# A change to a kernel

A Trainium2 kernel in raw Bass. Each change is traced through the code before it is run; then its result is given, and at the end why.

## The inputs

From the reference program:

~~~python
kernel_name = 'mk_prb_d1_jaxref_r4_ea2a1b'
~~~

The reference program's inputs, by name, type and shape:

~~~text
L0_attn_u: float32 [1, 2048, 1024]
L0_attn_Lambda_ri: float32 [64, 2]
L0_attn_p_ri: float32 [64, 2]
L0_attn_q_ri: float32 [64, 2]
L0_attn_Vc_ri: float32 [64, 64, 2]
L0_attn_Ct_ri: float32 [1, 64, 2]
L0_attn_Bp: float32 [64, 1]
L0_attn_D: float32 [1]
L0_attn_log_step: float32 [1]
L0_ffn_gate_Wq: int32 [2752, 512]
L0_ffn_up_Wq: int32 [2752, 512]
L0_ffn_down_Wq: int32 [1024, 1376]
L0_ffn_gate_scale: float32 [2752, 16]
L0_ffn_gate_zero: float32 [2752, 16]
L0_ffn_up_scale: float32 [2752, 16]
L0_ffn_up_zero: float32 [2752, 16]
L0_ffn_down_scale: float32 [1024, 43]
L0_ffn_down_zero: float32 [1024, 43]
~~~

## The kernel

This version passes the check below. Parts that the changes do not touch are left out, as marked.

~~~python
import numpy as np
import concourse.bass as bass
from concourse import mybir
from contextlib import ExitStack
S, H, I, NS = 2048, 1024, 2752, 64
P = 128
SB = 512
GROUP = 64
NG = 10
NT = 21
TAIL = 96
TB = 64
KH = 4
KC = 11
NU = 44
L = H
M8 = L // P
EPS = 1e-5
XS_LOG = 8
XS, WS, HS = 2.0 ** XS_LOG, 2.0 ** 10, 2.0 ** -2
A11, A12, S2, S1, S3, S4, A22 = range(7)
B11, B21, T2, T1, T3, B22, T4 = range(7)
BANK = (0, 1, 0, 2, 0, 2, 0)
OPENS = (True, True, False, True, False, False, False)
TURN = (0, 3, 2, 1, 4, 5, 6)
TURN_POS = {j: i for i, j in enumerate(TURN)}
W_ORDER = (B11, B21, B22, T1, T3, T2, T4)
D_ORDER = (B11, B21, B22, T1, T4, T3, T2)
W_POS = {j: i for i, j in enumerate(W_ORDER)}
D_POS = {j: i for i, j in enumerate(D_ORDER)}
T_ORDER = (T1, T3, T2, T4)
T_POS = {j: i for i, j in enumerate(T_ORDER)}
E_ORDER = (A11, S3)
L_ORDER = (A12, A22, S1, S2, S4)
E_POS = {j: i for i, j in enumerate(E_ORDER)}
L_POS = {j: i for i, j in enumerate(L_ORDER)}
H_PLACE = {A11: (0, 0), S3: (0, 0), S2: (0, 0), S1: (0, 1), A12: (1, 0), S4: (1, 0), A22: (1, 1)}
W_PLACE = {B11: (0, 0), T1: (0, 0), B21: (0, 1), T4: (0, 1), T3: (1, 0), B22: (1, 1), T2: (1, 1)}
def unit(t, p):
    if t < 2:
        return 2 * p + t
    if t == 20:
        return 43 if p else 40
    if t == 21:
        return 41 + p
    return 4 * (t // 2) + 2 * (t % 2) + p
def products_before(n):
    return 7 * n if n <= 41 else 7 * 41 + 2 * (n - 41) + (5 if n > 43 else 0)
def full(n):
    return n if n <= 40 else 41
def full_before(n):
    return n - 1 if n <= 40 else 40
PHASE_A = products_before(NU)
def split_step(n, i):
    return 2 * (n - 3) + i
def half_steps(t):
    if t % 7 == 5:
        return [(t // 7 + 1, 0)] if t // 7 + 1 <= NG else []
    if t % 7 == 0:
        return [(t // 7, 1)] if t // 7 <= NG else []
    return []
# ... lines 62 to 76 left out
SLABS = _slabs()
SLAB = {s: m for m, s in enumerate(SLABS)}
NIBBLES = [sum(s[0] != "tail" for s in SLABS[:m + 1]) for m in range(len(SLABS))]
def slab_gate(t):
    return SLAB["gate", t]
def slab_up(t):
    return SLAB["up", t]
def down_slab(g, kh, half):
    return SLAB["down", g, half] if g < NG else SLAB["tail", kh, half]
def slab_arrived(m):
    return sum(64 if s[:2] == ("tail", 0) else 32 for s in SLABS[m % 2:m + 1:2])
def split_place(g, j):
    return 7 * g + D_POS[j]
def sum_place(g, j):
    return 4 * g + T_POS[j]
SPLITS = 7 * (NG + 1)
def conv_pieces(sp_, i):
    if sp_ == 0:
        return [] if i < 3 else [10, 11] if i == 13 else [i - 3]
    return [12 * sp_ + i - 2] if i >= 2 else []
def s4_plus_int4_swiglu(nc, x_d, raw_gate, raw_up, raw_v, raw_down, raw_tail,
# ... lines 98 to 101 left out
    ALU, ACT, AX = mybir.AluOpType, mybir.ActivationFunctionType, mybir.AxisListType
    ctx = ExitStack()
    with ctx:
        def sem(name):
            return ctx.enter_context(nc.semaphore(name))
        BASE, END = 1152, 229344
        ctx.enter_context(nc.sbuf_tensor("arena", [P, (END - BASE) // 4 - 8], f32))
        size = {f32: 4, i32: 4, f16: 2}
        def at(name, shape, dt, place):
            n = size[dt]
            for d in shape[1:]:
                n *= d
            assert place % 32 == 0 and place + n <= END - BASE, (name, place, n)
            return nc.alloc_sbuf_tensor_at(name, shape, dt, offset=BASE + place)
# ... lines 116 to 149 left out
        def small(name, shape, dt=f32):
            n = size[dt]
            for d in shape[1:]:
                n *= d
            t = at(name, shape, dt, place[0])
            place[0] += (n + 31) // 32 * 32
            return t
# ... lines 157 to 183 left out
        px = [ctx.enter_context(nc.psum_tensor(f"px{i}", [P, SB], f32)) for i in range(2)]
        py = [ctx.enter_context(nc.psum_tensor(f"py{i}", [P, SB], f32)) for i in range(2)]
        pz = [ctx.enter_context(nc.psum_tensor(f"pz{i}", [P, SB], f32)) for i in range(2)]
        pv = [ctx.enter_context(nc.psum_tensor(f"pv{i}", [P, SB], f32)) for i in range(2)]
        banks = (px, py, pz)
        kpad = nc.dram_tensor("kpad", [2, P + L // 2], f32, kind="Internal").ap()
        h_d = nc.dram_tensor("h_d", [8, 7, P, KC, 2 * P], f16, kind="Internal").ap()
        w_d = nc.dram_tensor("w_d", [7, P, KC, 2 * SB], f16, kind="Internal").ap()
        xc_d = nc.dram_tensor("xc_d", [2, 2, P, 2, 2, KH, SB], f16, kind="Internal").ap()
# ... lines 193 to 198 left out
        dhi_done, dlo_done, dsum_done = (sem(n) for n in ("dhi_done", "dlo_done", "dsum_done"))
        prod_done, snap_done, u1_done, sil_done, u2_done, hf_done = \
            (sem(n) for n in ("prod_done", "snap_done", "u1_done", "sil_done", "u2_done", "hf_done"))
        ehi_done, elo_done, lhi_done, llo_done, hs3_done, hsum_done, hzero_done = \
            (sem(n) for n in ("ehi_done", "elo_done", "lhi_done", "llo_done", "hs3_done", "hsum_done", "hzero_done"))
# ... lines 204 to 219 left out
        def w_place_of(j):
            mat, kh = W_PLACE[j]
            return wf[:, 0, mat, :, kh * 256:(kh + 1) * 256]
        def w_dest(t, j, part):
            return wo[t % 2][:, j, part, :].rearrange("p (a w) -> p a w", a=2)
        def v_source(j):
            return wf[:, 0, 1, :, 0:256] if j == 2 else wf[:, 0, 0, :, j * 256:(j + 1) * 256]
        def d_place_of(g, j):
            half_, kh = W_PLACE[j]
            return wf[:, 1, half_, kh, :]
        def d_dest(q):
            return ds[q % 3][:, :, :]
        def h_place_of(p, j):
            t, b = H_PLACE[j]
            return hf[p][:, t, b, :].rearrange("p (i s) -> p i s", i=4)
        def x_dest(q, j, part):
            return xo[q // 4][:, j, part, :, (q % 4) * P:(q % 4 + 1) * P]
        def head_bank(n):
            return (pv[0], pv[1], px[1], py[1], pz[1])[n % 5] if n < 28 else pv[n % 2]
        def head_bank_free(n):
            if n < 5:
                return 0
            if n < 28:
                return n - 4
            return max(n - 1, 28 if n < 30 else 0)
        HT = {A11: (0, 0), A12: (0, 1), A22: (1, 1)}
        SUM_ORDER = (S1, S3, S2, S4)
        def x_tiles(q):
            return x_first[q] if q < 4 else x_second[q % 2]
        def x_sum(q, i):
            return sum_first[q % 3][:, i, :] if q < 4 else sum_second[i][:, :]
        def u_views(i, part):
            v = xc[i][:, :, part, :, :].rearrange("p a k s -> p a (k s)")
            return v[:, :, 0:2 * P], v[:, :, 2 * P:4 * P]
        def u_dest(i, part):
            return us[i][:, part, :, :].rearrange("p k s -> p (k s)").rearrange("p (a w) -> p a w", a=2)
        block = ctx.enter_context(nc.Block())
        @block.sync
        def _(sp):
            def load_x(q):
                b = 8 * (q // 4) + q % 4
                if q >= 6:
                    sp.wait_ge(xt_done, 7 * (q - 1))
                s = (0, 1, 2, 3, 4, 5, 4, 5)[q]
                for h in range(2):
                    sp.dma_start(x_tiles(q)[:, h, :], x_d[(b + 4 * h) * P:(b + 4 * h + 1) * P, :]).then_inc(x_in[s], 16)
            def load_slab(m, words, scales):
                slot = m % 2
                if m >= 2:
                    sp.wait_ge(deq_done, m - 1)
                sp.dma_start(raw[:, slot, :], words).then_inc(slab_in[slot], 16)
                sp.dma_start(sz[:, slot, :, :].rearrange("p z w -> p (z w)"),
                             scales[:, None, :].broadcast_to((4, 32, 1024))).then_inc(slab_in[slot], 16)
# ... lines 273 to 298 left out
            def down_step(n, i):
                t = split_step(n, i)
                for g, h in half_steps(t):
                    load(down_slab(g, 0, h) + 2)
                    if g == NG:
                        load(down_slab(g, 1, h) + 2)
                if 1 <= t <= SPLITS:
                    store_w((t - 1) // 7, D_ORDER[(t - 1) % 7])
            def store_h(g, p, j):
                if j in E_POS:
                    sp.wait_ge(elo_done, 2 * (2 * g + p) + E_POS[j] + 1)
                else:
                    sp.wait_ge(llo_done, 5 * (2 * g + p) + L_POS[j] + 1)
                sp.dma_start(h_d[4 * p:4 * p + 4, j, :, g, :].rearrange("i p w -> p i w"),
                             hs[:, j, :, :, :].rearrange("p i a s -> p i (a s)")).then_inc(hs_out[j], 16)
            def store_w(g, j):
                q = split_place(g, j)
                sp.wait_ge(dlo_done, q + 1)
                sp.dma_start(w_d[j, :, g, :], d_dest(q).rearrange("p a w -> p (a w)"))\
                    .then_inc(ds_out[q % 3], 16)
            def store_xc(p, blk, kh, j):
                sp.dma_start(xc_d[p, blk, :, kh, :, :, :].rearrange("p a k s -> p (a k s)"),
                             xo[p][:, j, :, :, :].rearrange("p a k s -> p (a k s)")).then_inc(xc_out, 16)
            def load_angle(n):
                m = n - 8
                if m > 0:
                    sp.wait_ge(resolvent_done, m)
                sp.dma_start(angle[:, :, :], angle_d[m:m + 1].broadcast_to((P, 2, P))).then_inc(angle_in, 16)
# ... lines 327 to 351 left out
            for p in range(2):
                for blk, kh, j in ((0, 0, A11), (0, 1, A12), (1, 0, S1), (1, 1, A22)):
                    store_xc(p, blk, kh, j)
            load(slab_gate(2) + 2)
            down_step(2, 0)
            store_h(0, 0, A11)
            store_h(0, 0, S3)
            down_step(2, 1)
            for j in L_ORDER:
                store_h(0, 0, j)
            load(slab_up(2) + 2)
# ... lines 363 to 366 left out
            for g in range(1, NG):
# ... lines 368 to 371 left out
                if g > 1:
                    for j in (S1, S2, S4):
                        store_h(g - 1, 0, j)
                down_step(n, 0)
                store_h(g - 1, 1, A12)
                store_h(g - 1, 1, A22)
                load(slab_up(2 * g + 1) + 2)
                down_step(n, 1)
                if 2 <= g <= 3:
                    load_angle(4 * g + 1)
                store_h(g - 1, 1, S1)
                down_step(n + 1, 0)
                store_h(g - 1, 1, S2)
                store_h(g, 0, A11)
                down_step(n + 1, 1)
                store_h(g - 1, 1, S4)
                store_h(g, 0, S3)
                if 2 <= g <= 3:
                    load_angle(4 * g + 2)
                load(slab_gate(2 * g + 2) + 2)
                down_step(n + 2, 0)
                store_h(g, 1, A11)
                load(slab_up(2 * g + 2) + 2)
                down_step(n + 2, 1)
                store_h(g, 1, S3)
                if 2 <= g <= 3:
                    load_angle(4 * g + 3)
                down_step(n + 3, 0)
                store_h(g, 0, A12)
                store_h(g, 0, A22)
                down_step(n + 3, 1)
                if g == 1:
                    load_angle(8)
                    sp.wait_ge(kzero_done, 1)
                    for h in range(2):
                        sp.dma_start(kpad[h:h + 1, 0:P], zrow[0:1, :]).then_inc(kpad_out, 16)
                if g == 6:
                    sp.wait_ge(krow_done, 1)
                    sp.dma_start(kpad[:, P:].rearrange("n (b a) -> b n a", b=M8), krow[:, :, :]).then_inc(kpad_out, 16)
            load(slab_gate(21) + 2)
            for j in (S1, S2, S4):
                store_h(NG - 1, 0, j)
            down_step(40, 0)
            store_h(NG - 1, 1, A12)
            store_h(NG - 1, 1, A22)
            down_step(40, 1)
            store_h(NG - 1, 1, S1)
            down_step(41, 0)
            store_h(NG - 1, 1, S2)
            store_h(NG, 0, A11)
            down_step(41, 1)
            store_h(NG - 1, 1, S4)
            store_h(NG, 0, S3)
            def load_wd(j):
                for g in (NG - 2, NG - 1, NG):
                    q = split_place(g, j)
                    sp.wait_ge(ds_out[q % 3], 16 * (q // 3 + 1))
                sp.dma_start(wd[j][:, :, :, :].rearrange("p k a w -> p (k a w)"),
                             w_d[j].rearrange("p k w -> p (k w)")).then_inc(wd_in[j], 16)
            def load_hr(sp_, j, s):
                n = 7 * sp_ + j
                slot = 2 * (n % 2) + s
                if n >= 2:
                    sp.wait_ge(down_done, 2 * (n - 2) + s + 1)
                if sp_ in (0, 2) and s == 0:
                    sp.wait_ge(hs_out[j], 16 * (21 + sp_ // 2))
                sp.dma_start(hr[slot][:, :, :, :].rearrange("p k a s -> p (k a s)"),
                             h_d[2 * sp_ + s, j].rearrange("p k w -> p (k w)")).then_inc(hr_in[slot], 16)
            def load_acc(sp_, s):
                if sp_ > 0:
                    sp.wait_ge(out_done[s], 32 * sp_)
                tile = 8 * (sp_ // 2) + 2 * (sp_ % 2) + s
                for h in range(2):
                    sp.dma_start(acc[s][:, h, :], x_d[(tile + 4 * h) * P:(tile + 4 * h + 1) * P, :])\
                        .then_inc(acc_in[s], 16)
            def load_xc(sp_, s, h):
                n = 4 * sp_ + 2 * s + h
                if n >= 2:
                    sp.wait_ge(conv_done, 3 * (n - 1))
                    sp.wait_ge(u_done, n - 1)
                i = 2 * (sp_ % 2) + s
                sp.dma_start(xc[h][:, :, :, :, :].rearrange("p a b k s -> p (a b k) s"),
                             xc_d[sp_ // 2, h, :, :, :, :, i * P:(i + 1) * P].rearrange("p a b k s -> p (a b k) s"))\
                    .then_inc(xc_in[h], 16)
            def store_out(sp_, s):
                tile = 8 * (sp_ // 2) + 2 * (sp_ % 2) + s
                sp.wait_ge(acc_done, 14 * sp_ + 12 + s + 1)
                sp.wait_ge(conv_added, 12 * sp_ + 6 * s + 6)
                for h in range(2):
                    sp.dma_start(out_d[(tile + 4 * h) * P:(tile + 4 * h + 1) * P, :], acc[s][:, h, :])\
                        .then_inc(out_done[s], 16)
            sp.wait_ge(wlo_done, 7 * 21 + 3)
            load_wd(0)
            store_h(NG, 0, A12)
            store_h(NG, 0, A22)
            sp.wait_ge(prod_done, products_before(42))
            load_hr(0, 0, 0)
            load_hr(0, 0, 1)
            for j in (S1, S2, S4):
                store_h(NG, 0, j)
            sp.dma_start(flip[:, :], flip_d).then_inc(flip_in, 16)
            sp.wait_ge(kpad_out, 48)
            for n in range(2):
                sp.dma_start(kshift[:, n, :], bass.AP(kpad.tensor, n * (P + L // 2) + 1, [[1, P], [1, SB]]))\
                    .then_inc(kshift_in, 16)
            store_h(NG, 1, A12)
            store_h(NG, 1, A22)
            sp.wait_ge(prod_done, PHASE_A)
            load_hr(0, 1, 0)
            load_hr(0, 1, 1)
            sp.wait_ge(hf_done, 88)
            for i in range(3):
                sp.wait_ge(ds_out[i], 16 * ((SPLITS - 1 - i) // 3 + 1))
            load_acc(0, 0)
            load_acc(0, 1)
            sp.wait_ge(xc_out, 16 * 8)
            load_xc(0, 0, 0)
            load_hr(0, 2, 0)
            load_hr(0, 2, 1)
            load_xc(0, 0, 1)
            load_hr(0, 3, 0)
            load_hr(0, 3, 1)
            load_wd(5)
            load_hr(0, 4, 0)
            load_xc(0, 1, 0)
            load_hr(0, 4, 1)
            for j in (A11, S3, S1, S2, S4):
                store_h(NG, 1, j)
            load_hr(0, 5, 0)
            load_hr(0, 5, 1)
            load_xc(0, 1, 1)
            for j in range(7):
                sp.wait_ge(hs_out[j], 16 * 22)
            load_wd(6)
            load_hr(0, 6, 0)
            load_hr(0, 6, 1)
            for sp_ in range(1, 4):
                for j in range(7):
                    if j == 1:
                        store_out(sp_ - 1, 0)
                        load_acc(sp_, 0)
                    load_hr(sp_, j, 0)
                    if j == 0:
                        load_xc(sp_, 0, 0)
                    if j == 4:
                        load_xc(sp_, 1, 0)
                    if j == 1:
                        store_out(sp_ - 1, 1)
                        load_acc(sp_, 1)
                    load_hr(sp_, j, 1)
                    if j == 1:
                        load_xc(sp_, 0, 1)
                    if j == 5:
                        load_xc(sp_, 1, 1)
            store_out(3, 0)
            store_out(3, 1)
            for s in range(2):
                sp.wait_ge(out_done[s], 128)
        @block.gpsimd
        def _(pool):
            pool.memset(below[:, :], -15.0 / 32).then_inc(below_done, 1)
            pool.memset(half[:, :], -0.5).then_inc(pool_order, 1)
            pool.memset(zrow[:, :], 0.0).then_inc(kzero_done, 1)
            pool.memset(sc[:, 7:8], float(np.e)).then_inc(pool_order, 1)
            def x_rstd(q):
                c = slice(2 * q, 2 * q + 2)
                if q == 0:
                    pool.wait_ge(pool_order, 2)
                pool.wait_ge(stat_done, q + 1)
                pool.tensor_tensor(rstd[:, c], vs[:, c], half[:, :], ALU.pow).then_inc(pool_order, 1)
                pool.wait_ge(pool_order, q + 3)
                pool.tensor_tensor(nmr[:, c], negm[:, c], rstd[:, c], ALU.mult).then_inc(rstd_done, 1)
            def x_sums(q):
                pool.wait_ge(xn_done, 2 * q + 2)
                if q == 3:
                    pool.wait_ge(xt_done, 7)
                if q >= 5:
                    pool.wait_ge(xt_done, 7 * q)
                x = x_tiles(q)
                a11, a12, a21, a22 = (x[:, h, c * SB:(c + 1) * SB] for h in range(2) for c in range(2))
                o1, o3, o2, o4 = (x_sum(q, i) for i in range(4))
                pool.tensor_tensor(o1, a21, a22, ALU.add).then_inc(xsum_done, 1)
                pool.tensor_tensor(o3, a11, a21, ALU.subtract).then_inc(xsum_done, 1)
                pool.wait_ge(xsum_done, 4 * q + 2)
                pool.tensor_tensor(o2, a22, o3, ALU.subtract).then_inc(xsum_done, 1)
                pool.wait_ge(xsum_done, 4 * q + 3)
                pool.tensor_tensor(o4, a12, o2, ALU.subtract).then_inc(xsum_done, 1)
            def w_low(t, j):
                pool.wait_ge(whi_done, 7 * t + W_POS[j] + 1)
                pool.tensor_tensor(w_dest(t, j, 1), w_place_of(j), w_dest(t, j, 0), ALU.subtract).then_inc(wlo_done, 1)
            def v_low(j):
                pool.wait_ge(whi_done, 7 * 21 + j + 1)
                pool.tensor_tensor(w_dest(21, j, 1), v_source(j), w_dest(21, j, 0), ALU.subtract).then_inc(wlo_done, 1)
            def d_low(g, j):
                q = split_place(g, j)
                pool.wait_ge(dhi_done, q + 1)
                pool.tensor_tensor(d_dest(q)[:, 1, :], d_place_of(g, j), d_dest(q)[:, 0, :], ALU.subtract)\
                    .then_inc(dlo_done, 1)
            def down_step(n, i):
                t = split_step(n, i)
                for g, h in half_steps(t):
                    if g == NG:
                        pool.wait_ge(dlo_done, split_place(NG - 1, T2 if h else T4) + 1)
                        pool.memset(wf[0:P - TB, 1, h, 1, :], 0.0).then_inc(wzero_done, 1)
                if 0 <= t < SPLITS:
                    d_low(t // 7, D_ORDER[t % 7])
            def h_low(g, p, j):
                if j in E_POS:
                    pool.wait_ge(ehi_done, 2 * (2 * g + p) + E_POS[j] + 1)
                    said = elo_done
                else:
                    pool.wait_ge(lhi_done, 5 * (2 * g + p) + L_POS[j] + 1)
                    said = llo_done
                pool.tensor_tensor(hs[:, j, :, 1, :], h_place_of(p, j), hs[:, j, :, 0, :], ALU.subtract)\
                    .then_inc(said, 1)
            def c22(n):
                pool.wait_ge(snap_done, 4 * full(n) + 4)
                pool.tensor_tensor(u3[:, :], u3[:, :], s5[:, :], ALU.add).then_inc(u2_done, 1)
            def h_zero(p):
                pool.wait_ge(llo_done, 5 * (2 * (NG - 1) + p) + 5)
                pool.wait_ge(hsum_done, 3 * (2 * (NG - 1) + p) + 3)
                pool.memset(hf[p][0:P - TB, 1, :, :], 0.0).then_inc(hzero_done, 1)
# ... lines 594 to 625 left out
            down_step(2, 0)
            h_low(0, 0, A11)
            h_low(0, 0, S3)
            down_step(2, 1)
            for j in L_ORDER:
                h_low(0, 0, j)
            c22(2)
            for j in (B11, B21):
                w_low(2, j)
            h_low(0, 1, A11)
            for j in (B22, T1, T3):
                w_low(2, j)
            down_step(3, 0)
            h_low(0, 1, S3)
            for j in (T2, T4):
                w_low(2, j)
# ... lines 642 to 645 left out
            for g in range(1, NG):
                n = 4 * g
                if g > 1:
                    for j in (S1, S2, S4):
                        h_low(g - 1, 0, j)
                h_low(g - 1, 1, A12)
                down_step(n, 0)
                w_low(2 * g + 1, B11)
                h_low(g - 1, 1, A22)
                w_low(2 * g + 1, B21)
                down_step(n, 1)
                c22(n)
                w_low(2 * g + 1, B22)
                h_low(g - 1, 1, S1)
                w_low(2 * g + 1, T1)
                w_low(2 * g + 1, T3)
                down_step(n + 1, 0)
                h_low(g - 1, 1, S2)
                h_low(g, 0, A11)
                w_low(2 * g + 1, T2)
                w_low(2 * g + 1, T4)
                down_step(n + 1, 1)
                c22(n + 1)
                h_low(g - 1, 1, S4)
                h_low(g, 0, S3)
                h_low(g, 1, A11)
                down_step(n + 2, 0)
                w_low(2 * g + 2, B11)
# ... lines 674 to 676 left out
                w_low(2 * g + 2, B22)
                h_low(g, 1, S3)
                w_low(2 * g + 2, T1)
                h_low(g, 0, A12)
                down_step(n + 3, 0)
                w_low(2 * g + 2, T3)
                h_low(g, 0, A22)
                w_low(2 * g + 2, T2)
                w_low(2 * g + 2, T4)
                down_step(n + 3, 1)
                c22(n + 3)
                if g == 5:
                    pool.wait_ge(kcol_done, 1)
                    pool.partition_all_reduce(kabs[:, :], kcol[:, :], P, bass.bass_isa.ReduceOp.absmax)\
                        .then_inc(kabs_done, 1)
            for j in (S1, S2, S4):
                h_low(NG - 1, 0, j)
            h_zero(0)
# ... lines 695 to 697 left out
            down_step(40, 0)
            h_low(NG - 1, 1, A12)
            h_low(NG - 1, 1, A22)
            down_step(40, 1)
            c22(40)
            h_low(NG - 1, 1, S1)
            down_step(41, 0)
            down_step(41, 1)
            h_low(NG - 1, 1, S2)
            h_low(NG, 0, A11)
            h_low(NG - 1, 1, S4)
            h_zero(1)
            h_low(NG, 0, S3)
            h_low(NG, 0, A12)
            h_low(NG, 0, A22)
            h_low(NG, 0, S1)
            h_low(NG, 0, S2)
            h_low(NG, 0, S4)
            h_low(NG, 1, A12)
            h_low(NG, 1, A22)
            c22(43)
            for j in (A11, S3, S1, S2, S4):
                h_low(NG, 1, j)
        @block.scalar
        def _(act):
            act.dma_start(ident[:, :], ident_d).then_inc(ident_in, 16)
            def normalize(q):
                act.wait_ge(rstd_done, q + 1)
                x = x_tiles(q)
                for h in range(2):
                    c = 2 * q + h
                    act.activation(x[:, h, :], x[:, h, :], ACT.Identity, scale=rstd[:, c:c + 1],
                                   bias=nmr[:, c:c + 1]).then_inc(xn_done, 1)
            def x_high(q, j):
                n = 7 * q + j
                act.wait_ge(xt_done, n + 1)
                act.activation(x_dest(q, j, 0), head_bank(n)[:, :].rearrange("p (k s) -> p k s", k=KH),
                               ACT.Copy).then_inc(xhi_done, 1)
            def nibble(m, w):
                slot = m % 2
                act.wait_ge(slab_in[slot], slab_arrived(m))
                byte = raw[:, slot, :].bitcast(u8).rearrange("p (w b) -> p w b", b=4)[:, :, 0]
                act.activation(w.bitcast(i32)[:, 0, :], byte, ACT.Identity, scale=1.0 / 16, bias=below[:, 0:1])\
                    .then_inc(nibble_done, 1)
            def gate_nibble(t):
                if t >= 1:
                    act.wait_ge(wlo_done, 7 * t)
                nibble(slab_gate(t), wf[:, 0, 0, :, :])
            def up_nibble(t):
                if t >= 1:
                    act.wait_ge(wlo_done, 7 * t)
                nibble(slab_up(t), wf[:, 0, 1, :, :])
            def down_nibble(g, h):
                if g >= 1:
                    act.wait_ge(dlo_done, split_place(g - 1, T2 if h else T4) + 1)
                nibble(SLAB["down", g, h], wf[:, 1, h, :, :])
            def w_high(t, j):
                if j in T_POS:
                    act.wait_ge(wsum_done, 4 * t + T_POS[j] + 1)
                else:
                    act.wait_ge(deq_done, (slab_up(t) if j == B22 else slab_gate(t)) + 1)
                if t >= 2:
                    act.wait_ge(prod_done, products_before(unit(t - 2, 1)) + TURN_POS[j] + 1)
                act.activation(w_dest(t, j, 0), w_place_of(j), ACT.Copy).then_inc(whi_done, 1)
            def v_high(j):
                if j == 2:
                    act.wait_ge(wsum_done, 4 * 21 + 1)
                else:
                    act.wait_ge(deq_done, slab_gate(21) + 1)
                act.wait_ge(prod_done, products_before(unit(19, 1)) + TURN_POS[j] + 1)
                act.activation(w_dest(21, j, 0), v_source(j), ACT.Copy).then_inc(whi_done, 1)
            def d_high(g, j):
                q = split_place(g, j)
                if j in T_POS:
                    act.wait_ge(dsum_done, sum_place(g, j) + 1)
                else:
                    half_, kh = W_PLACE[j]
                    act.wait_ge(deq_done, down_slab(g, kh, half_) + 1)
                    if g == NG and kh == 1:
                        act.wait_ge(wzero_done, half_ + 1)
                if q >= 3:
                    act.wait_ge(ds_out[q % 3], 16 * (q // 3))
                act.activation(d_dest(q)[:, 0, :], d_place_of(g, j), ACT.Copy).then_inc(dhi_done, 1)
            def down_step(n, i):
                t = split_step(n, i)
                for g, h in half_steps(t):
                    if g < NG:
                        down_nibble(g, h)
                if 0 <= t < SPLITS:
                    d_high(t // 7, D_ORDER[t % 7])
            def h_high(g, p, j):
                n = unit(2 * g + H_PLACE[j][0], p)
                if j == S3:
                    act.wait_ge(hs3_done, 2 * g + p + 1)
                elif j in (S1, S2, S4):
                    act.wait_ge(hsum_done, 3 * (2 * g + p) + (S1, S2, S4).index(j) + 1)
                else:
                    act.wait_ge(hf_done, 2 * n + H_PLACE[j][1] + 1)
                    if g == NG and j in (A12, A22):
                        act.wait_ge(hzero_done, p + 1)
                if g + p > 0:
                    act.wait_ge(hs_out[j], 16 * (2 * g + p))
                act.activation(hs[:, j, :, 0, :], h_place_of(p, j), ACT.Copy)\
                    .then_inc(ehi_done if j in E_POS else lhi_done, 1)
            def snap_s1(n):
                act.wait_ge(prod_done, products_before(n) + TURN_POS[0] + 1)
                if n == 43:
                    act.wait_ge(hf_done, 2 * (n - 2) + 2)
                act.activation(py[n % 2][:, :], px[n % 2][:, :], ACT.Copy).then_inc(snap_done, 1)
            def snap_s5(n):
                act.wait_ge(prod_done, products_before(n) + TURN_POS[3] + 1)
                if n >= 1:
                    act.wait_ge(u2_done, full(n))
                act.activation(s5[:, :], pz[n % 2][:, :], ACT.Copy).then_inc(snap_done, 1)
            def snap_u2(n):
                act.wait_ge(prod_done, products_before(n) + TURN_POS[2] + 1)
                if n >= 1:
                    act.wait_ge(hf_done, 2 * full_before(n) + 1)
                act.activation(u2[:, :], px[n % 2][:, :], ACT.Copy).then_inc(snap_done, 1)
            def snap_u3(n):
                act.wait_ge(prod_done, products_before(n) + TURN_POS[4] + 1)
                if n >= 1:
                    act.wait_ge(hf_done, 2 * full_before(n) + 2)
                act.activation(u3[:, :], px[n % 2][:, :], ACT.Copy).then_inc(snap_done, 1)
            def silu_first(n):
                act.wait_ge(prod_done, products_before(n) + TURN_POS[1] + 1)
                if n >= 1:
                    act.wait_ge(hf_done, 2 * full_before(n) + 1)
                act.activation(g1[:, :], py[n % 2][:, :], ACT.Silu, scale=1.0 / (XS * WS)).then_inc(sil_done, 1)
            def silu_second(n):
                act.wait_ge(prod_done, products_before(n) + 7)
                if n >= 1:
                    act.wait_ge(hf_done, 2 * n)
                act.activation(sil[:, :], px[n % 2][:, :], ACT.Silu, scale=1.0 / (XS * WS)).then_inc(sil_done, 1)
            def load_wd(j):
                for g in (NG - 2, NG - 1, NG):
                    q = split_place(g, j)
                    act.wait_ge(ds_out[q % 3], 16 * (q // 3 + 1))
                act.dma_start(wd[j][:, :, :, :].rearrange("p k a w -> p (k a w)"),
                              w_d[j].rearrange("p k w -> p (k w)")).then_inc(wd_in[j], 16)
            def silu_tail(n):
                act.wait_ge(prod_done, products_before(n) + 1)
                act.wait_ge(hf_done, 2 * n)
                act.activation(g1[P - TB:P, :], px[n % 2][0:TB, :], ACT.Silu, scale=1.0 / (XS * WS)).then_inc(sil_done, 1)
                act.wait_ge(prod_done, products_before(n) + 2)
                act.activation(sil[P - TB:P, :], py[n % 2][0:TB, :], ACT.Silu, scale=1.0 / (XS * WS)).then_inc(sil_done, 1)
            act.wait_ge(below_done, 1)
            gate_nibble(0)
            normalize(0)
            normalize(1)
            up_nibble(0)
            w_high(0, B11)
            w_high(0, B21)
            for j in range(7):
                x_high(0, j)
            normalize(2)
            w_high(0, B22)
            w_high(0, T1)
            w_high(0, T3)
            for j in range(7):
                x_high(1, j)
            normalize(3)
            w_high(0, T2)
            w_high(0, T4)
            for j in range(7):
                x_high(2, j)
            for j in range(7):
                x_high(3, j)
            normalize(4)
            gate_nibble(1)
            snap_s1(0)
            w_high(1, B11)
            w_high(1, B21)
            for j in range(2):
                x_high(4, j)
            normalize(5)
            up_nibble(1)
            snap_s5(0)
            for j in range(2, 4):
                x_high(4, j)
            snap_u2(0)
            for j in range(4, 6):
                x_high(4, j)
            snap_u3(0)
            x_high(4, 6)
            silu_first(0)
            w_high(1, B22)
            w_high(1, T1)
            w_high(1, T3)
            for j in range(0, 2):
                x_high(5, j)
            w_high(1, T2)
            w_high(1, T4)
            for j in range(2, 4):
                x_high(5, j)
            silu_second(0)
            normalize(6)
            for j in range(4, 7):
                x_high(5, j)
            snap_s1(1)
            for j in range(0, 2):
                x_high(6, j)
            normalize(7)
            snap_s5(1)
            for j in range(2, 4):
                x_high(6, j)
            snap_u2(1)
            for j in range(4, 7):
                x_high(6, j)
            snap_u3(1)
            silu_first(1)
            for j in range(7):
                x_high(7, j)
            silu_second(1)
            gate_nibble(2)
            h_high(0, 0, A11)
            snap_s1(2)
            down_step(2, 0)
            h_high(0, 0, A12)
            h_high(0, 0, S3)
            snap_s5(2)
            h_high(0, 0, A22)
            h_high(0, 0, S1)
            snap_u2(2)
            h_high(0, 0, S2)
            down_step(2, 1)
            snap_u3(2)
            silu_first(2)
            h_high(0, 0, S4)
            silu_second(2)
            up_nibble(2)
# ... lines 929 to 931 left out
            w_high(2, B21)
            h_high(0, 1, A11)
            snap_s5(3)
            w_high(2, B22)
            w_high(2, T1)
            snap_u2(3)
            w_high(2, T3)
            h_high(0, 1, S3)
            down_step(3, 1)
            snap_u3(3)
# ... lines 942 to 944 left out
            for g in range(1, NG):
# ... lines 946 to 948 left out
                if g > 1:
                    h_high(g - 1, 0, S2)
                    h_high(g - 1, 0, S4)
                snap_s1(n)
                h_high(g - 1, 1, A12)
                down_step(n, 0)
                w_high(2 * g + 1, B11)
                snap_s5(n)
                h_high(g - 1, 1, A22)
                w_high(2 * g + 1, B21)
                snap_u2(n)
                up_nibble(2 * g + 1)
                silu_first(n)
                down_step(n, 1)
                snap_u3(n)
                w_high(2 * g + 1, B22)
                h_high(g - 1, 1, S1)
                w_high(2 * g + 1, T1)
                silu_second(n)
                w_high(2 * g + 1, T3)
                snap_s1(n + 1)
                down_step(n + 1, 0)
                h_high(g - 1, 1, S2)
                h_high(g, 0, A11)
                snap_s5(n + 1)
                w_high(2 * g + 1, T2)
                snap_u2(n + 1)
                silu_first(n + 1)
                down_step(n + 1, 1)
                w_high(2 * g + 1, T4)
                snap_u3(n + 1)
                h_high(g - 1, 1, S4)
                h_high(g, 0, S3)
                gate_nibble(2 * g + 2)
                silu_second(n + 1)
                h_high(g, 1, A11)
                snap_s1(n + 2)
                down_step(n + 2, 0)
                w_high(2 * g + 2, B11)
                snap_s5(n + 2)
                w_high(2 * g + 2, B21)
                snap_u2(n + 2)
                up_nibble(2 * g + 2)
                silu_first(n + 2)
                down_step(n + 2, 1)
                snap_u3(n + 2)
                w_high(2 * g + 2, B22)
                h_high(g, 1, S3)
                w_high(2 * g + 2, T1)
                silu_second(n + 2)
                h_high(g, 0, A12)
                w_high(2 * g + 2, T3)
                snap_s1(n + 3)
                down_step(n + 3, 0)
                h_high(g, 0, A22)
                w_high(2 * g + 2, T2)
                snap_s5(n + 3)
                w_high(2 * g + 2, T4)
                snap_u2(n + 3)
                silu_first(n + 3)
                down_step(n + 3, 1)
                snap_u3(n + 3)
                h_high(g, 0, S1)
            gate_nibble(21)
            silu_second(39)
            h_high(NG - 1, 0, S2)
            h_high(NG - 1, 0, S4)
            snap_s1(40)
            down_step(40, 0)
            v_high(0)
            v_high(1)
            snap_s5(40)
            v_high(2)
            h_high(NG - 1, 1, A12)
            snap_u2(40)
            h_high(NG - 1, 1, A22)
            silu_first(40)
            down_step(40, 1)
            snap_u3(40)
            h_high(NG - 1, 1, S1)
            silu_second(40)
            h_high(NG - 1, 1, S2)
            down_step(41, 0)
            h_high(NG, 0, A11)
            h_high(NG - 1, 1, S4)
            h_high(NG, 0, S3)
            silu_tail(41)
            load_wd(1)
            load_wd(2)
            h_high(NG, 0, A12)
            h_high(NG, 0, A22)
            h_high(NG, 0, S1)
            h_high(NG, 0, S2)
            silu_tail(42)
            h_high(NG, 0, S4)
            snap_s1(43)
            h_high(NG, 1, A12)
            h_high(NG, 1, A22)
            snap_s5(43)
            snap_u2(43)
            silu_first(43)
            load_wd(3)
            snap_u3(43)
            silu_second(43)
            load_wd(4)
            for j in (A11, S3, S1, S2, S4):
                h_high(NG, 1, j)
            act.wait_ge(kscale_done, 1)
            scale = ksc[:, 0:1].bitcast(f32)
            act.wait_ge(flip_done, 1)
            act.activation(strip[0][:, 0, :], pv[0][:, :], ACT.Copy, scale=scale).then_inc(strip_hi, 1)
            act.wait_ge(flip_done, 2)
            act.activation(strip[1][:, 0, :], pv[1][:, :], ACT.Copy, scale=scale).then_inc(strip_hi, 1)
            act.wait_ge(csum_done, 1)
            act.activation(strip[2][:, 0, :], ctmp[:, :], ACT.Copy, scale=scale).then_inc(strip_hi, 1)
            for n in range(16):
                if n % 2 == 1:
                    act.wait_ge(csum_done, 1 + n + n // 2 + 1)
                    act.activation(xc[1][:, 0, 0, :, :].rearrange("p k s -> p (k s)"), ctmp[:, :], ACT.Copy)\
                        .then_inc(a_hi, 1)
                act.wait_ge(csum_done, 1 + (n + 1) + (n + 1) // 2)
                if n >= 2:
                    act.wait_ge(conv_done, 3 * (n - 1))
                act.activation(us[n % 2][:, 0, :, :].rearrange("p k s -> p (k s)"), ctmp[:, :], ACT.Copy)\
                    .then_inc(u_hi, 1)
        @block.tensor
        def _(pe):
            pe.wait_ge(ident_in, 16)
            def x_transposes(q, j):
                n = 7 * q + j
                if j in HT:
                    h, c = HT[j]
                    pe.wait_ge(xn_done, 2 * q + h + 1)
                    src = x_tiles(q)[:, h, c * SB:(c + 1) * SB]
                else:
                    i = SUM_ORDER.index(j)
                    pe.wait_ge(xsum_done, 4 * q + i + 1)
                    src = x_sum(q, i)
                if head_bank_free(n):
                    pe.wait_ge(xlo_done, head_bank_free(n))
                for kk in range(KH):
                    first = 2 * P * (kk % 2) + kk // 2
                    done = pe.transpose(head_bank(n)[:, kk * P:(kk + 1) * P], src[:, first:first + 2 * P - 1:2], ident[:, :])
                done.then_inc(xt_done, 1)
            def products(n, t, p, j):
                if n == 0:
                    pe.wait_ge(xlo_done, 22 + j)
                if n == 2:
                    pe.wait_ge(xlo_done, 50 + j)
                if p == 0:
                    pe.wait_ge(wlo_done, 7 * t + W_POS[j] + 1)
                if j == 0 and n == 43:
                    pe.wait_ge(hf_done, 2 * (n - 2) + 2)
                elif j == 0 and n >= 2:
                    pe.wait_ge(sil_done, 2 * (n - 2) + 2)
                if j == 3 and n >= 2:
                    pe.wait_ge(u1_done, min(n, 41) - 1)
                if j in (1, 2, 4, 5, 6):
                    pe.wait_ge(snap_done, 4 * full(n) + {1: 1, 2: 1, 4: 3, 5: 2, 6: 4}[j])
                bank = banks[BANK[j]][n % 2]
                if j == 0 and n < 2:
                    pe.matmul(py[n][:, :], wo[t % 2][:, 0, 0, 0:P], xo[p][:, 0, 0, 0, :], start=True, stop=True)
                for k in range(KH):
                    for wp, xp in ((0, 0), (0, 1), (1, 0)):
                        done = pe.matmul(bank[:, :], wo[t % 2][:, j, wp, k * P:(k + 1) * P], xo[p][:, j, xp, k, :],
                                         start=(j in (0, 3) and k == 0 and wp == 0 and xp == 0),
                                         stop=(k == KH - 1 and wp == 1), skip_group_check=j not in (0, 3))
                done.then_inc(prod_done, 1)
            def tail_products(n, p):
                for b in range(2):
                    bank = banks[b][n % 2]
                    if p == 0:
                        pe.wait_ge(wlo_done, 7 * 21 + 2 + b)
                    pe.wait_ge(sil_done, 2 * (n - 2) + 2)
                    parts = ((A11, 0), (A12, 1)) if b == 0 else ((S1, 0), (A22, 2))
                    for i, (xj, vj) in enumerate(parts):
                        for k in range(KH):
                            for wp, xp in ((0, 0), (0, 1), (1, 0)):
                                done = pe.matmul(bank[:, :], wo[1][:, vj, wp, k * P:(k + 1) * P], xo[p][:, xj, xp, k, :],
                                                 start=(i == 0 and k == 0 and wp == 0 and xp == 0),
                                                 stop=(i == 1 and k == KH - 1 and wp == 1))
                    done.then_inc(prod_done, 1)
            def s4_steps(n):
                if 9 <= n < 9 + M8:
                    m = n - 9
                    pe.wait_ge(resolvent_done, m + 1)
                    pe.matmul(pv[0][:, 8 * m:8 * m + 8], s4w[:, 2 + m % 2, :], vw[:, :], start=True, stop=True)\
                        .then_inc(cauchy_done, 1)
                if n == 18:
                    pe.wait_ge(roots_done, 1)
                    pe.wait_ge(tab_in, 48)
# ... lines 1140 to 1167 left out
            def down(sp_, j, s):
# ... lines 1169 to 1175 left out
                if j == 0:
                    if sp_ == 0:
                        pe.wait_ge(hf_done, 2 * (42 + s) + (2 if s else 1))
                    else:
                        pe.wait_ge(acc_done, base - 14 + 12)
                if j == 1:
                    if sp_ == 0:
                        pe.wait_ge(hf_done, 2 * (42 + s) + 2)
                    else:
                        pe.wait_ge(acc_done, base - 14 + 2)
# ... lines 1186 to 1234 left out
        def _(dve):
            chain = [0]
            def link(ins):
                chain[0] += 1
                ins.then_inc(dve_order, 1)
                dve.wait_ge(dve_order, chain[0])
# ... lines 1241 to 1255 left out
            def x_low(q, j):
                n = 7 * q + j
                dve.wait_ge(xhi_done, n + 1)
                dve.tensor_tensor(x_dest(q, j, 1), head_bank(n)[:, :].rearrange("p (k s) -> p k s", k=KH),
                                  x_dest(q, j, 0), ALU.subtract).then_inc(xlo_done, 1)
            def dequantize(m, w):
                slot = m % 2
                dve.wait_ge(slab_in[slot], slab_arrived(m))
                q, r = w.bitcast(i32), raw[:, slot, :]
                link(dve.tensor_scalar(q[:, 1, :], r, 15, None, ALU.bitwise_and))
                dve.wait_ge(nibble_done, NIBBLES[m])
                link(dve.tensor_tensor(w, q, sz[:, slot, 1:2, :].broadcast_to((P, 2, 512)), ALU.subtract))
                dve.scalar_tensor_tensor(out=w, in0=w, scalar=WS, in1=sz[:, slot, 0:1, :].broadcast_to((P, 2, 512)),
                                         op0=ALU.mult, op1=ALU.mult).then_inc(deq_done, 1)
            def gate(t):
                if t >= 1:
                    dve.wait_ge(wlo_done, 7 * t)
                dequantize(slab_gate(t), wf[:, 0, 0, :, :])
            def up(t):
                if t >= 1:
                    dve.wait_ge(wlo_done, 7 * t)
                dequantize(slab_up(t), wf[:, 0, 1, :, :])
            def down_words(g, h):
                if g >= 1:
                    dve.wait_ge(dlo_done, split_place(g - 1, T2 if h else T4) + 1)
                if g < NG:
                    dequantize(SLAB["down", g, h], wf[:, 1, h, :, :])
                else:
                    tail_words(0, h)
                    tail_words(1, h)
# ... lines 1286 to 1316 left out
            def v_sum():
                dve.wait_ge(deq_done, slab_gate(21) + 1)
                dve.tensor_tensor(v_source(2), v_source(1), v_source(0), ALU.subtract).then_inc(wsum_done, 1)
# ... lines 1320 to 1336 left out
            def c12(n):
                dve.wait_ge(prod_done, products_before(n) + TURN_POS[5] + 1)
                dve.wait_ge(snap_done, 4 * full(n) + 3)
                dve.tensor_tensor(u2[:, :], pz[n % 2][:, :], u2[:, :], ALU.add).then_inc(u1_done, 1)
            def down_step(n, i):
                t = split_step(n, i)
                for g, h in half_steps(t):
                    down_words(g, h)
                if t % 7 == 1 and 0 <= t // 7 <= NG:
                    d_sum(t // 7, T1)
                    d_sum(t // 7, T3)
                if t % 7 == 3 and 0 <= t // 7 <= NG:
                    d_sum(t // 7, T2)
                    d_sum(t // 7, T4)
            def h_free(n, t, p, b):
                g = t // 2
                if g >= 1:
                    dve.wait_ge(llo_done, 5 * (2 * (g - 1) + p) + ((4, 3), (5, 2))[t % 2][b])
            def h_first(n, t, p):
                dve.wait_ge(sil_done, 2 * n + 1)
                dve.wait_ge(u1_done, full(n) + 1)
                h_free(n, t, p, 0)
                dve.scalar_tensor_tensor(out=hf[p][:, t % 2, 0, :], in0=u2[:, :], scalar=HS / (XS * WS), in1=g1[:, :],
                                         op0=ALU.mult, op1=ALU.mult).then_inc(hf_done, 1)
            def h_second(n, t, p):
                dve.wait_ge(sil_done, 2 * n + 2)
                dve.wait_ge(u2_done, full(n) + 1)
                h_free(n, t, p, 1)
                dve.scalar_tensor_tensor(out=hf[p][:, t % 2, 1, :], in0=u3[:, :], scalar=HS / (XS * WS), in1=sil[:, :],
                                         op0=ALU.mult, op1=ALU.mult).then_inc(hf_done, 1)
            def h_tail(n, p):
                r = slice(P - TB, P)
                dve.wait_ge(sil_done, 2 * n + 1)
                dve.wait_ge(hzero_done, p + 1)
                dve.scalar_tensor_tensor(out=hf[p][r, 1, 0, :], in0=px[n % 2][r, :], scalar=HS / (XS * WS), in1=g1[r, :],
                                         op0=ALU.mult, op1=ALU.mult).then_inc(hf_done, 1)
                dve.wait_ge(sil_done, 2 * n + 2)
                dve.scalar_tensor_tensor(out=hf[p][r, 1, 1, :], in0=py[n % 2][r, :], scalar=HS / (XS * WS), in1=sil[r, :],
                                         op0=ALU.mult, op1=ALU.mult).then_inc(hf_done, 1)
            def h_s3(g, p):
                n = unit(2 * g, p)
                dve.wait_ge(hf_done, 2 * n + 2)
                dve.wait_ge(elo_done, 2 * (2 * g + p) + 1)
                a = hf[p][:, 0, 0, :]
                dve.tensor_tensor(a, a, hf[p][:, 0, 1, :], ALU.subtract).then_inc(hs3_done, 1)
            def h_s12(g, p):
                q = 2 * g + p
                n = max(unit(2 * g, p), unit(2 * g + 1, p))
                a, a21, a22 = hf[p][:, 0, 0, :], hf[p][:, 0, 1, :], hf[p][:, 1, 1, :]
                dve.wait_ge(hf_done, 2 * n + 2)
                if g == NG:
                    dve.wait_ge(hzero_done, p + 1)
                dve.tensor_tensor(a21, a21, a22, ALU.add).then_inc(hsum_done, 1)
                dve.wait_ge(hs3_done, q + 1)
                dve.wait_ge(elo_done, 2 * q + 2)
                dve.tensor_tensor(a, a22, a, ALU.subtract).then_inc(hsum_done, 1)
            def h_s4(g, p):
                q = 2 * g + p
                dve.wait_ge(llo_done, 5 * q + L_POS[A12] + 1)
                dve.wait_ge(hsum_done, 3 * q + 2)
                a12 = hf[p][:, 1, 0, :]
                dve.tensor_tensor(a12, a12, hf[p][:, 0, 0, :], ALU.subtract).then_inc(hsum_done, 1)
# ... lines 1399 to 1413 left out
                def outer(a, b_):
                    return a[:, :, None].broadcast_to((P, 2, 2)), b_[:, None, :].broadcast_to((P, 2, 2))
# ... lines 1416 to 1450 left out
            def cauchy_sums():
                dve.wait_ge(cauchy_done, M8)
                sums = pv[0][:, 0:8 * M8].rearrange("p (m j) -> p j m", j=8)
                dve.tensor_copy(e[:, 3:11, :], sums).then_inc(s4_read, 1)
# ... lines 1455 to 1502 left out
            def kernel_rows():
                dve.wait_ge(kt_done, 1)
                dve.tensor_copy(krow[:, :, :], pv[0][0:M8, 0:P].rearrange("b (a n) -> b n a", n=2)).then_inc(krow_done, 1)
# ... lines 1506 to 1784 left out
def _columns():
    r = np.arange(P)
    tiles = [256 * g + 2 * r + nib for g in range(NG) for nib in range(2)]
    even, odd = 2560 + 2 * np.arange(TAIL), 2561 + 2 * np.arange(TAIL)
    return np.concatenate(tiles + [even, odd])
def _proj_words(wq):
    t = wq[_columns()].T.reshape(4, P, I)
    main = t[:, :, :NT * P].reshape(4, P, NT, P).transpose(2, 1, 0, 3).reshape(NT, P, 512)
    return main, t[:, :, NT * P:]
def _proj_sz(scale, zero):
    order = _columns()
    t = np.stack([scale[order].T, zero[order].T]).reshape(2, 4, 4, I)
    main = t[..., :NT * P].reshape(2, 4, 4, NT, P).transpose(3, 2, 0, 1, 4).reshape(NT, 4, 1024)
    return main, t[..., NT * P:]
def _down_sz(scale, zero):
    t = np.stack([scale.T, zero.T]).reshape(2, I // GROUP, 2, 512)
    main = t[:, :4 * NG].reshape(2, NG, 4, 2, 512).transpose(1, 3, 2, 0, 4).reshape(NG, 2, 4, 1024)
    return main, t[:, 4 * NG:].transpose(2, 1, 0, 3).reshape(2, 3, 1024)
def kernel(**inputs):
# ... lines 1804 to 1822 left out
    for name, arr in arrays.items():
        arr = np.ascontiguousarray(arr)
        feeds[f"in_{name}"] = arr
        args.append(nc.dram_tensor(f"in_{name}", arr.shape, mybir.dt.from_np(arr.dtype), kind="ExternalInput").ap())
    out = nc.dram_tensor("out", (S, H), mybir.dt.float32, kind="ExternalOutput").ap()
# ... lines 1828 to 1831 left out
~~~

## The check

Each version is built for the chip and then run in the instruction-level simulator with its race detector on. The run must end, and the outputs must be finite and agree with the reference within bounds. A version can fail by a data race, a semaphore race, a deadlock, NaN or inf, wrong values, a read of memory that it has not written, or a refusal by the build. The simulator fills memory that was never written with NaN and refuses most reads of bytes that still belong to an earlier tile.

## Change 1, to the kernel above

~~~diff
--- before.py
+++ after.py
@@ -462,20 +462,16 @@
                         .then_inc(out_done[s], 16)
             sp.wait_ge(wlo_done, 7 * 21 + 3)
             load_wd(0)
-            store_h(NG, 0, A12)
-            store_h(NG, 0, A22)
+            for j in (A12, A22, S1, S2, S4):
+                store_h(NG, 0, j)
             sp.wait_ge(prod_done, products_before(42))
             load_hr(0, 0, 0)
             load_hr(0, 0, 1)
-            for j in (S1, S2, S4):
-                store_h(NG, 0, j)
             sp.dma_start(flip[:, :], flip_d).then_inc(flip_in, 16)
             sp.wait_ge(kpad_out, 48)
             for n in range(2):
                 sp.dma_start(kshift[:, n, :], bass.AP(kpad.tensor, n * (P + L // 2) + 1, [[1, P], [1, SB]]))\
                     .then_inc(kshift_in, 16)
-            store_h(NG, 1, A12)
-            store_h(NG, 1, A22)
             sp.wait_ge(prod_done, PHASE_A)
             load_hr(0, 1, 0)
             load_hr(0, 1, 1)
@@ -484,25 +480,27 @@
                 sp.wait_ge(ds_out[i], 16 * ((SPLITS - 1 - i) // 3 + 1))
             load_acc(0, 0)
             load_acc(0, 1)
+            for j in L_ORDER[:2]:
+                store_h(NG, 1, j)
+            load_hr(0, 2, 0)
+            load_hr(0, 2, 1)
             sp.wait_ge(xc_out, 16 * 8)
             load_xc(0, 0, 0)
-            load_hr(0, 2, 0)
-            load_hr(0, 2, 1)
             load_xc(0, 0, 1)
+            for j in (A11, S3, S1, S2, S4):
+                store_h(NG, 1, j)
+            load_wd(5)
             load_hr(0, 3, 0)
             load_hr(0, 3, 1)
-            load_wd(5)
+            load_xc(0, 1, 0)
             load_hr(0, 4, 0)
-            load_xc(0, 1, 0)
             load_hr(0, 4, 1)
-            for j in (A11, S3, S1, S2, S4):
-                store_h(NG, 1, j)
-            load_hr(0, 5, 0)
-            load_hr(0, 5, 1)
-            load_xc(0, 1, 1)
             for j in range(7):
                 sp.wait_ge(hs_out[j], 16 * 22)
             load_wd(6)
+            load_hr(0, 5, 0)
+            load_xc(0, 1, 1)
+            load_hr(0, 5, 1)
             load_hr(0, 6, 0)
             load_hr(0, 6, 1)
             for sp_ in range(1, 4):
@@ -1042,8 +1040,6 @@
             silu_tail(42)
             h_high(NG, 0, S4)
             snap_s1(43)
-            h_high(NG, 1, A12)
-            h_high(NG, 1, A22)
             snap_s5(43)
             snap_u2(43)
             silu_first(43)
@@ -1051,6 +1047,8 @@
             snap_u3(43)
             silu_second(43)
             load_wd(4)
+            h_high(NG, 1, A12)
+            h_high(NG, 1, A22)
             for j in (A11, S3, S1, S2, S4):
                 h_high(NG, 1, j)
             act.wait_ge(kscale_done, 1)
~~~

### Trace

1. The hunks in order.
   - SP, tail of phase A: `store_h(NG, 0, S1/S2/S4)` moves ahead of `load_hr(0, 0, *)`. `store_h(NG, 1, A12/A22)` leaves its place before `load_hr(0, 1, *)`.
   - SP, `sp_` = 0: those two stores now follow `load_acc`. `load_hr(0, 2, *)` precedes the `xc_out` wait. The five other stores and `load_wd(5)` precede `load_hr(0, 3, *)`. `load_xc(0, 1, 0)` precedes `load_hr(0, 4, 0)`. The `hs_out` waits and `load_wd(6)` precede `load_hr(0, 5, *)`. `load_xc(0, 1, 1)` sits between the two j=5 loads.
   - ACT: `h_high(NG, 1, A12/A22)` moves from after `snap_s1(43)` to after `load_wd(4)`. It touches `hs`, `hf[1]` and `lhi_done`.

2. Can SP stall on S4 of (10,0)? `store_h` waits `llo_done` ≥ 5·20+5 = 105. Pool issues those lows before any low of (10,1). ACT issues `h_high(NG, 0, S4)` after `silu_tail(42)`. Its visible waits concern units 40 to 42 and `hs_out`, never `hr_in`. `load_hr(0,0)` keeps `prod_done` ≥ products_before(42), so it only becomes later.

3. Does the ACT move close a cycle through Pool? Pool keeps `h_low(NG, 1, A12)`, `h_low(NG, 1, A22)`, then `c22(43)`. The first waits `lhi_done` ≥ 106, now given only after `silu_second(43)`. Does ACT up to there need `c22(43)`?
   - `snap_s5(43)` waits `u2_done` ≥ full(43) = 41, met by c22(0) to c22(40).
   - `snap_u2(43)` and `snap_u3(43)` wait `hf_done` ≥ 81 and 82.
   - `silu_second(43)` waits `hf_done` ≥ 86, which is the end of unit 42, and all seven products of 43.
   - Those products wait `snap_done` up to 168, `u1_done` ≥ 40 and `hf_done` ≥ 84.
   - `load_wd(4)` waits `ds_out`, whose last store is at t = 77 in SP's `down_step(41, 1)`.

   None needs u2_done = 42. `c22(43)` then runs and `h_second(43)` takes `hf_done` to 88. No cycle.

4. Moved `h_high` operands. A12 waits `hf_done` ≥ 85, `hzero_done` ≥ 2 and `hs_out[A12]` ≥ 336. Store (10,0) for A12 is early on SP. `h_s4(10,1)` overwrites the A12 place only after `llo_done` ≥ 106, so the later read is safe. `h_s12` only reads the A22 place. The order of `lhi_done` increments (106, 107, then S1..S4) is unchanged.

5. Waits lost with the removed stores. `load_hr(0,1)` no longer has llo ≥ 107 before it; it keeps `prod_done` ≥ PHASE_A. `load_acc` keeps `hf_done` ≥ 88. That value requires `c22(43)`, queued on Pool behind both lows with the write of `u3`, so the llo 107 point remains behind it in practice. The `hr[2..3]` placement is left out; the old wait was set for the stores' own `hs` pieces.

6. `load_hr(0, 2, s)` waits `down_done` ≥ 1 and 2. Does `down(0,0,*)` need xc? Its printed waits are `hf_done` 85 and 88. conv_pieces(0, i) is empty for i < 3, so no conv piece runs before i=3. Closed, except for the left-out lines of `down`.

7. Does a store (10,1) wait on a down step that needs `hr(0,3)`? S4 needs `llo_done` = 110, hence `h_high(NG,1,S4)` and DVE's `h_s4(10,1)`, whose place in DVE order is left out. ACT writes all strips after that `h_high`, and conv piece 0 at i=3 should need strips. In the passing code DVE therefore could not hold `h_s4(10,1)` behind a down step of i ≥ 4. Steps 0 to 5 use j ≤ 2, which are loaded before the stores. No deadlock shown.

8. xc slots. `load_xc(0,1,0)`, n=2, waits `conv_done` ≥ 3: pieces 0, 1, 2 at i = 3, 4, 5, inputs j ≤ 2, already loaded. `load_xc(0,1,1)`, n=3, waits 6: piece 5 at i=8, j=4 s=0, loaded before. `load_hr(0,5,1)` behind it needs `down_done` ≥ 8. Both progress, and `xc[h]` is guarded by the same waits.

9. Semaphore `hs_out[j]`. `load_hr(0,j,0)` for j = 3 and 4 waits 336 while the 22nd store may be counting. The 22nd store is behind an `h_high` that waited for 336, so only the 21 earlier stores can meet it. It writes `h_d[4:8]`; these loads read `h_d[0]` and `h_d[1]`. The Trainium skill's warning on DMAs sharing a semaphore is answered by that wait.

10. `load_wd(6)` keeps all seven waits at 352. `load_wd(5)` loses `down_done` 3 and 4, but gains llo 110. Its address is left out; the old code issued it before the last `hs`/`hf` use, so it does not lie there. Some kernel-work buffer beneath it cannot be excluded.

11. Forecast: no fault follows from printed lines. The riskiest new access is the earlier `load_wd(5)`, and the riskiest order is stores before `load_hr(0,3)`. The latter closes with `[i - 3]` in `conv_pieces` and ACT's strips after its last `h_high`. A pass is expected.

Verdict before the run: it passes the check (chance of passing: 80 in 100).

### Result

The version failed with a data race.

~~~text
RaceCondition: Single-core race (core 0)
WRITE(g1_62) without proper synchronization with prior op READ(g1_62) which is DVE instruction #812, but this WRITE is only synchronized with DVE instructions through #811.
Prior Instruction I-13344 : DVE TensorScalarPtr wait:S[hzero_done]>=2 out=[dt.float32@hf1_65_set+132096:[[2048, 64], [1, 512]]] in=[dt.float32@px0_set+32768:[[512, 64], [1, 512]], 0.00000095367431640625, dt.float32@g1_62_set+32768:[[512, 64], [1, 512]]] op0=AluOpType.mult reverse0=False op1=AluOpType.mult reverse1=False apply_transpose=False is_tensor_scalar_addr=False is_scalar_tensor_tensor=True is_tensor_tensor_scan=False negate_second_output=False  update:S[hf_done]++1
Current Instruction I-4221 : ACT Activation wait:S[hf_done]>=81 out=[dt.float32@g1_62_set:[[512, 128], [1, 512]]] in=[dt.float32@py1_set:[[512, 128], [1, 512]], 0, 0.000003814697265625, 0] func=ActivationFunctionType.Silu  update:S[sil_done]++1
~~~

## Trying a fix

The current instruction writes all of `g1` from `py1` after `hf_done` ≥ 81. That is `silu_first(43)`, since `2 * full_before(43) + 1` is 81. The prior instruction, DVE #812, waits `hzero_done` ≥ 2 and reads `px0` and `g1` rows 64 to 127. That is the first multiply of `h_tail(42, 1)`, whose completion takes `hf_done` to 85. Before the change, `h_high(NG, 1, A12)` and `h_high(NG, 1, A22)` made ACT wait for 85 and 86 ahead of `silu_first(43)`. Moving them after `load_wd(4)` removed that cover. A repair can supply `hf_done` ≥ 85 before the write. `2 * n - 1` gives it and leaves every n up to 40 unchanged, so the move stays. `silu_second(43)` already waits 86; `u2` and `u3` are not read by tails.

~~~diff
--- before.py
+++ after.py
@@ -821,5 +821,5 @@
                 act.wait_ge(prod_done, products_before(n) + TURN_POS[1] + 1)
                 if n >= 1:
-                    act.wait_ge(hf_done, 2 * full_before(n) + 1)
+                    act.wait_ge(hf_done, 2 * n - 1)
                 act.activation(g1[:, :], py[n % 2][:, :], ACT.Silu, scale=1.0 / (XS * WS)).then_inc(sil_done, 1)
             def silu_second(n):
~~~

`silu_first(43)` now waits 85, the value that DVE #812 gives, so its write of `g1` follows the read. The passing kernel made ACT wait 86 even earlier, so no new cycle should arise. No count or space changes. What remains is a fault hidden by this one: `load_wd(5)`, `load_wd(6)` and `load_hr(0, 1, s)` run with fewer waits ahead of them, and their buffers' places are left out. That keeps a pass likely but not certain. Chance of passing: 77 in 100.

The patched version passed the check.

The pass confirms that `2 * n - 1`, the only hunk, cures the fault; the patched version was not run on a chip. It orders no more than the read of `g1` needs and gives up no part of the change. Leaving `h_high(NG, 1, A12)` before `silu_first(43)` would also serve. The forecast's "fewer waits ahead" is one-sided for `load_wd(5)`: it loses those of `load_hr(0, 3, s)` and gains those of five stores.

## Why change 1 failed

The rule that decides the case is in the Trainium skill's page "Trainium Architecture — The Big Picture": engines synchronize only through semaphores. ACT may therefore reuse a buffer only after a wait that covers its last reader on DVE, directly or through another engine's waits. Here a neighbour's wait had done that work, for a different buffer. A chip has no other order here, so `g1` could be overwritten before it is read (not run).

The trace in hindsight. Step 4 computed the decisive number, "A12 waits `hf_done` ≥ 85", but used it only to clear the moved call's own operands. It never asked what later ACT instructions had drawn from that wait. Step 5 listed lost waits for SP alone.

Step 3 walked ACT up to `silu_second(43)` looking for a cycle. It gave thresholds for `snap_u2`, `snap_u3` and `silu_second`, and passed over `silu_first(43)`, whose printed threshold of 81 does not count that reader.

Step 2's list of ACT's waits leaves out those on `ds_out` in `load_wd(1)` and `load_wd(2)`; none is on `hr_in`, so its finding stands. Step 8 leaves out the `u_done` wait beside `conv_done` in `load_xc`. Step 11 weighed only SP's order of loads and stores, and the patched version passed with that order as the change left it. Its "no fault follows from printed lines" is false: the waits of `silu_first` and the reads in `h_tail` are both printed.

To carry over. When a call that contains waits moves later on an engine, recompute the thresholds of every instruction it no longer precedes and check each overwritten buffer's last reader against them, especially where a helper such as `full_before` skips units that use the same buffer.
